# Pair operands rebuilt from a second tensor-engine transpose of the embeddings, with sample-major operand layout, parity-split field order and extra PSUM bank uses

A Trainium2 kernel in raw Bass, reviewed for correctness before it was run.

## The reference

~~~python
import numpy as np
import jax
import jax.numpy as jnp
def _softmax(x, axis=-1):
    return jax.nn.softmax(x, axis=axis)
def _gelu(x):
    return jax.nn.gelu(x, approximate=True)
def _silu(x):
    return jax.nn.silu(x)
def _sigmoid(x):
    return jax.nn.sigmoid(x)
def _layernorm(x, axis=-1, eps=1e-05):
    m = jnp.mean(x, axis=axis, keepdims=True)
    v = jnp.var(x, axis=axis, keepdims=True)
    return (x - m) / jnp.sqrt(v + eps)
def _scatter_add(tgt, idx, src, axis=0):
    return tgt.at[idx].add(src)
def _segment_sum(src, seg, n):
    return jax.ops.segment_sum(src, seg, n)
kernel_name = 'mk_rec_standalone_d1_rec_r8_9939aa'
def setup_inputs(seed: int=0):
    np.random.seed(seed)
    _w = jnp.asarray
    def _rec_inputs():
        import jax
        import jax.numpy as jnp
        _rk = jax.random.key(seed)
        r_x_dense = -0.00338568 + 1.0005 * jax.random.normal(jax.random.fold_in(_rk, 1), (1024, 13), jnp.float32)
        r_x_sparse = jnp.stack([jax.random.randint(jax.random.fold_in(jax.random.fold_in(_rk, 2), 0), (1024,), 6, 49999, jnp.int32), jax.random.randint(jax.random.fold_in(jax.random.fold_in(_rk, 2), 1), (1024,), 4, 49989, jnp.int32), jax.random.randint(jax.random.fold_in(jax.random.fold_in(_rk, 2), 2), (1024,), 0, 49999, jnp.int32), jax.random.randint(jax.random.fold_in(jax.random.fold_in(_rk, 2), 3), (1024,), 0, 49991, jnp.int32), jax.random.randint(jax.random.fold_in(jax.random.fold_in(_rk, 2), 4), (1024,), 1, 49996, jnp.int32), jax.random.randint(jax.random.fold_in(jax.random.fold_in(_rk, 2), 5), (1024,), 1, 6250, jnp.int32), jax.random.randint(jax.random.fold_in(jax.random.fold_in(_rk, 2), 6), (1024,), 0, 49994, jnp.int32), jax.random.randint(jax.random.fold_in(jax.random.fold_in(_rk, 2), 7), (1024,), 6, 49999, jnp.int32), jax.random.randint(jax.random.fold_in(jax.random.fold_in(_rk, 2), 8), (1024,), 0, 6250, jnp.int32), jax.random.randint(jax.random.fold_in(jax.random.fold_in(_rk, 2), 9), (1024,), 5, 49999, jnp.int32), jax.random.randint(jax.random.fold_in(jax.random.fold_in(_rk, 2), 10), (1024,), 2, 49994, jnp.int32), jax.random.randint(jax.random.fold_in(jax.random.fold_in(_rk, 2), 11), (1024,), 5, 49997, jnp.int32), jax.random.randint(jax.random.fold_in(jax.random.fold_in(_rk, 2), 12), (1024,), 0, 49999, jnp.int32), jax.random.randint(jax.random.fold_in(jax.random.fold_in(_rk, 2), 13), (1024,), 1, 49998, jnp.int32), jax.random.randint(jax.random.fold_in(jax.random.fold_in(_rk, 2), 14), (1024,), 1, 49994, jnp.int32), jax.random.randint(jax.random.fold_in(jax.random.fold_in(_rk, 2), 15), (1024,), 2, 6250, jnp.int32), jax.random.randint(jax.random.fold_in(jax.random.fold_in(_rk, 2), 16), (1024,), 4, 49999, jnp.int32), jax.random.randint(jax.random.fold_in(jax.random.fold_in(_rk, 2), 17), (1024,), 0, 6250, jnp.int32), jax.random.randint(jax.random.fold_in(jax.random.fold_in(_rk, 2), 18), (1024,), 1, 49998, jnp.int32), jax.random.randint(jax.random.fold_in(jax.random.fold_in(_rk, 2), 19), (1024,), 1, 49998, jnp.int32), jax.random.randint(jax.random.fold_in(jax.random.fold_in(_rk, 2), 20), (1024,), 2, 49998, jnp.int32), jax.random.randint(jax.random.fold_in(jax.random.fold_in(_rk, 2), 21), (1024,), 2, 49995, jnp.int32), jax.random.randint(jax.random.fold_in(jax.random.fold_in(_rk, 2), 22), (1024,), 3, 49998, jnp.int32), jax.random.randint(jax.random.fold_in(jax.random.fold_in(_rk, 2), 23), (1024,), 2, 49997, jnp.int32), jax.random.randint(jax.random.fold_in(jax.random.fold_in(_rk, 2), 24), (1024,), 9, 6250, jnp.int32), jax.random.randint(jax.random.fold_in(jax.random.fold_in(_rk, 2), 25), (1024,), 2, 49993, jnp.int32)], axis=1)
        return (r_x_dense, r_x_sparse)
    r_x_dense, r_x_sparse = _rec_inputs()
    def _L0_rec_setup():
        import jax, jax.numpy as jnp
        import numpy as np
        N_DENSE = 13
        N_FIELDS = 26
        VOCAB = 6250
        K = 64
        BATCH = 2048
        HID = N_FIELDS * (N_FIELDS - 1) // 2 + N_FIELDS * K + N_DENSE
        key = jax.random.key(seed)
        ks = jax.random.split(key, 7)
        x_dense = jax.random.normal(ks[0], (BATCH, N_DENSE), dtype=jnp.float32)
        x_sparse = jax.random.randint(ks[1], (BATCH, N_FIELDS), 0, VOCAB)
        lim_e = np.sqrt(6.0 / (VOCAB + K))
        emb_tables = jax.random.uniform(ks[2], (N_FIELDS, VOCAB, K), minval=-lim_e, maxval=lim_e, dtype=jnp.float32)
        lim1 = np.sqrt(1.0 / HID)
        w1 = jax.random.uniform(ks[3], (HID, HID), minval=-lim1, maxval=lim1, dtype=jnp.float32)
        b1 = jax.random.uniform(ks[4], (HID,), minval=-lim1, maxval=lim1, dtype=jnp.float32)
        w2 = jax.random.uniform(ks[5], (HID, 1), minval=-lim1, maxval=lim1, dtype=jnp.float32)
        b2 = jax.random.uniform(ks[6], (1,), minval=-lim1, maxval=lim1, dtype=jnp.float32)
        return {'x_dense': x_dense, 'x_sparse': x_sparse, 'emb_tables': emb_tables, 'w1': w1, 'b1': b1, 'w2': w2, 'b2': b2}
    _L0_rec_all = _L0_rec_setup()
    _L0_rec_in = {k: v for k, v in _L0_rec_all.items() if k in ('emb_tables', 'w1', 'b1', 'w2', 'b2')}
    del _L0_rec_all
    return {'r_x_dense': r_x_dense, 'r_x_sparse': r_x_sparse, 'L0_rec_emb_tables': _L0_rec_in['emb_tables'], 'L0_rec_w1': _L0_rec_in['w1'], 'L0_rec_b1': _L0_rec_in['b1'], 'L0_rec_w2': _L0_rec_in['w2'], 'L0_rec_b2': _L0_rec_in['b2']}
def reference(r_x_dense, r_x_sparse, L0_rec_emb_tables, L0_rec_w1, L0_rec_b1, L0_rec_w2, L0_rec_b2):
    import jax
    import jax.numpy as jnp
    def _L0_rec_ref(x_dense, x_sparse, emb_tables, w1, b1, w2, b2):
        import jax, jax.numpy as jnp
        import numpy as np
        N_DENSE = 13
        N_FIELDS = 26
        VOCAB = 6250
        K = 64
        BATCH = 2048
        HID = N_FIELDS * (N_FIELDS - 1) // 2 + N_FIELDS * K + N_DENSE
        B = x_dense.shape[0]
        field_idx = jnp.arange(N_FIELDS)
        sparse_embed = emb_tables[field_idx[None, :], x_sparse]
        z = sparse_embed.reshape(B, N_FIELDS * K)
        gram = jnp.einsum('bik,bjk->bij', sparse_embed, sparse_embed)
        iu, ju = jnp.triu_indices(N_FIELDS, k=1)
        inner = gram[:, iu, ju]
        dnn_in = jnp.concatenate([x_dense, z, inner], axis=-1)
        h = jax.nn.relu(dnn_in @ w1 + b1)
        out = jax.nn.sigmoid(h @ w2 + b2)
        return out
    y = _L0_rec_ref(r_x_dense, r_x_sparse, L0_rec_emb_tables, L0_rec_w1, L0_rec_b1, L0_rec_w2, L0_rec_b2)
    return y
_drawn_inputs = setup_inputs
def setup_inputs(seed=0):
    import zlib
    import numpy as np
    out = dict(_drawn_inputs(seed))
    spreads = {}
    factors = {'r_x_dense': 5.385,
     'L0_rec_emb_tables': 8.0,
     'L0_rec_w1': 6.286,
     'L0_rec_b1': 8.0,
     'L0_rec_w2': 7.992}
    for name, (base, spread) in spreads.items():
        noise = np.random.default_rng([zlib.crc32(name.encode()), seed]).standard_normal(out[name].shape)
        drawn = base * np.exp(spread * noise) if base else spread * noise
        out[name] = jnp.asarray(drawn.astype(out[name].dtype))
    for name, factor in factors.items():
        out[name] = (out[name] * factor).astype(out[name].dtype)
    return out
~~~

## The kernel before

This version passed the check below.

~~~python
import concourse.bass as bass
from concourse import mybir
from contextlib import ExitStack
def product_interaction_mlp_kernel(nc, x_dense, x_sparse, emb, w1, b1, w2, b2, out):
    fp32 = mybir.dt.float32
    f32r = mybir.dt.float32r
    i32 = mybir.dt.int32
    ALU = mybir.AluOpType
    ACT = mybir.ActivationFunctionType
    AX = mybir.AxisListType
    P = 128
    BATCH, DENSE = x_dense.shape
    FIELDS, VOCAB, K = emb.shape
    HID = w1.shape[0]
    TILES = BATCH // P
    GROUP = 2
    PAIRS = FIELDS * (FIELDS - 1) // 2
    FP = FIELDS // 2
    TAIL = PAIRS + DENSE + 1
    TT = -(-TAIL // P)
    KT = FP + TT
    LAST = TAIL - (TT - 1) * P
    HALVES = 2
    CW = [502, 500]
    HW = sum(CW)
    HSTEP = HID - HW
    BATCHES = [(0, 3), (3, 4), (7, 4), (11, FP - 11)]
    QUAD = 32
    SIDES = 4
    APART = P // SIDES
    GB = 4
    GBANKS = APART // GB
    RAW = 4
    SPL = 6
    ALONE = 11
    WARM_UP = 48
    LEAD = 4
    XS = 4
    STEPS = HALVES * TILES // GROUP
    TURN = [(0, k, [t]) for t in range(GROUP) for k in range(ALONE)]
    TURN += [(0, k, list(range(GROUP))) for k in range(ALONE, KT)]
    for n in range(1, STEPS):
        TURN += [(n, k, [n // HALVES * GROUP + b for b in range(GROUP)]) for k in range(KT)]
    TURNS = len(TURN)
    PLAN = [
        ([-1, 2, 6, 10], [0.5, 3.5, 7.5, 10.1],
         [10.6, 10.6, 10.6, 10.6, 10.6, 10.6, 10.6, 10.6], [12.5], [13.5]),
        ([10.8, 13, 16, 19], [11.6, 14.5, 18.5, 21.1],
         [21.5, 21.5, 21.5, 21.5, 21.6, 21.6, 21.6, 21.6], [22.8], [23.7]),
        ([22.8, 22.9, 24.9, 26.9], [24.3, 26, 27, 29],
         [30.1, 30.1, 31.1, 31.1, 32.1, 32.1, 32.1, 32.1], [33.1], [35.5]),
        ([37, 37.5, 40.5, 41.5], [40, 40, 42, 43],
         [44.5, 44.5, 45.5, 45.5, 46.5, 46.5, 47.5, 47.5], [48.5], [51]),
        ([50, 52, 54, 56], [51.5, 53.5, 55.5, 57.5],
         [58.5, 58.5, 59.5, 59.5, 60.5, 60.5, 61.5, 61.5], [62.5], [63.5]),
        ([64, 66, 68, 70], [65.5, 67.5, 69.5, 71.5],
         [72.5, 72.5, 73.5, 73.5, 74.5, 74.5, 75.5, 75.5], [76.9], [79.5]),
        ([79, 81, 83, 85], [80.5, 82.5, 84.5, 86.5],
         [87.5, 87.5, 88.5, 88.5, 89.5, 89.5, 90.5, 90.5], [91.5], [92.5]),
        ([92, 94, 96, 98], [93.5, 95.5, 97.5, 99.4],
         [100.6, 100.6, 101.6, 101.6, 102.6, 102.6, 103.6, 103.6], [104.5], [105.5]),
    ]
    WARM = [(2.1, 5), (6.1, 5), (10.2, 9), (12.2, 1), (13.1, 5), (17.1, 4), (20.1, 6), (21.1, 5),
            (23.2, 8)]
    plan = [(int(10 * u + 0.5), t, "TOGRX".index(kind), q, kind)
            for t, tile_plan in enumerate(PLAN) for kind, places in zip("TOGRX", tile_plan)
            for q, u in enumerate(places)]
    plan += [(int(10 * u + 0.5), TILES + i, len("TOGRX"), n, "W") for i, (u, n) in enumerate(WARM)]
    EARLY, LATE = {}, {}
    for u, t, _, q, kind in sorted(plan):
        (EARLY if u % 10 < 5 else LATE).setdefault(u // 10, []).append((kind, t, q))
    FIRST = -1
    ORDER = [e for u in range(FIRST, TURNS) for e in EARLY.get(u, []) + LATE.get(u, [])]
    def count(kinds, event):
        return sum(e[0] in kinds for e in ORDER[:ORDER.index(event) + 1])
    USES = [e for e in ORDER if e[0] not in "OR"]
    BANKS = 4
    def bank(event):
        return side[USES.index(event) % BANKS]
    def placed(q, s):
        quad = (APART * s + GB * q) // QUAD
        m0 = GB * q % QUAD
        return slice(QUAD * quad, QUAD * (quad + 1)), slice(m0, m0 + GB)
    emb_rows = emb.rearrange("f v k -> (f v) k")
    def row_of(i):
        return sum(FIELDS - 1 - m for m in range(i))
    with ExitStack() as ctx:
        def sb(name, shape, dt):
            return ctx.enter_context(nc.sbuf_tensor(name, shape, dt))
        def pb(name):
            return ctx.enter_context(nc.psum_tensor(name, [P, 512], fp32))
        def sem(name):
            return ctx.enter_context(nc.semaphore(name))
        idx = sb("idx", [P, TILES, FIELDS], i32)
        wrap = sb("wrap", [P, TILES, FIELDS], i32)
        base = sb("base", [P, TILES, FIELDS], i32)
        ident = sb("ident", [P, P], fp32)
        dense = sb("dense", [P, TILES, DENSE], fp32)
        w2b = sb("w2b", [P, HALVES, HW], fp32)
        b2b = sb("b2b", [TILES, 1], fp32)
        z = sb("z", [P, 2, FIELDS * K], fp32)
        x_hi = sb("x_hi", [P, XS, KT, P], f32r)
        x_lo = sb("x_lo", [P, XS, KT, P], f32r)
        pair_u = sb("pair_u", [P, SIDES, QUAD, APART], f32r)
        pair_v = sb("pair_v", [P, FIELDS, P], f32r)
        gram = sb("gram", [P, QUAD, FIELDS], fp32)
        square = sb("square", [P, FIELDS, QUAD], fp32)
        tail = sb("tail", [P, TT * P], fp32)
        w_raw = sb("w_raw", [P, RAW, HW], fp32)
        w_hi = sb("w_hi", [P, SPL, HW], f32r)
        w_lo = sb("w_lo", [P, SPL, HW], f32r)
        weighed = sb("weighed", [P, 2, 512], fp32)
        parts = sb("parts", [P, TILES * 2 * HALVES], fp32)
        logits = sb("logits", [P, TILES], fp32)
        y = sb("y", [TILES, P], fp32)
        acc = [pb(f"acc{j}") for j in range(4)]
        side = [pb(f"side{j}") for j in range(BANKS)]
        idx_in = sem("idx_in")
        dense_in = sem("dense_in")
        w2_in = sem("w2_in")
        b2_in = sem("b2_in")
        w_in = [sem(f"w_in{j}") for j in range(RAW)]
        base_done = sem("base_done")
        ident_zero = sem("ident_zero")
        ident_done = sem("ident_done")
        idx_step = sem("idx_step")
        idx_done = sem("idx_done")
        w2_zero = sem("w2_zero")
        gathered = [[sem(f"gathered{z}_{q}") for q in range(len(BATCHES))] for z in range(2)]
        transposed = sem("transposed")
        x_hi_done = sem("x_hi_done")
        x_lo_done = sem("x_lo_done")
        pairs_act = sem("pairs_act")
        pairs_dve = sem("pairs_dve")
        gram_made = sem("gram_made")
        gram_act = sem("gram_act")
        gram_dve = sem("gram_dve")
        pad_zero = sem("pad_zero")
        turned = sem("turned")
        tail_done = sem("tail_done")
        w_hi_done = sem("w_hi_done")
        w_lo_done = sem("w_lo_done")
        w_used = sem("w_used")
        acc_made = sem("acc_made")
        acc_read = sem("acc_read")
        sum_done = sem("sum_done")
        y_made = sem("y_made")
        y_done = sem("y_done")
        out_done = sem("out_done")
        block = ctx.enter_context(nc.Block())
        def ahead(u):
            return [m for m in range(2, TURNS) if max(m - LEAD, 0) == u]
        def last_of(n):
            return max(u for u in range(TURNS) if TURN[u][0] == n)
        def gram_counts(n):
            return (n + 1) // 2, n // 2
        def raw_count(m):
            return 16 * sum(3 if TURN[i][1] == KT - 1 else 1 for i in range(m % RAW, m + 1, RAW))
        @block.sync
        def _(sp):
            sp.dma_start(idx[:], x_sparse.rearrange("(t p) f -> p t f", p=P)).then_inc(idx_in, 16)
            def load_piece(m):
                k, h = TURN[m][1], TURN[m][0] % HALVES
                cols, slot = slice(h * HSTEP, h * HSTEP + HW), m % RAW
                if m >= RAW:
                    sp.wait_ge(w_lo_done, m - RAW + 1)
                if k < KT - 1:
                    r = DENSE + P * k
                    sp.dma_start(w_raw[:, slot, :], w1[r:r + P, cols]).then_inc(w_in[slot], 16)
                else:
                    n = PAIRS - (TT - 1) * P
                    sp.dma_start(w_raw[0:n, slot, :], w1[HID - n:HID, cols]).then_inc(w_in[slot], 16)
                    sp.dma_start(w_raw[n:n + DENSE, slot, :], w1[0:DENSE, cols]).then_inc(w_in[slot], 16)
                    sp.dma_start(w_raw[n + DENSE:LAST, slot, :],
                                 b1[cols].unsqueeze(0)).then_inc(w_in[slot], 16)
            for m in range(LEAD):
                if m >= 2:
                    sp.wait_ge(w_lo_done, m - 1)
                load_piece(m)
            sp.dma_start(dense[:], x_dense.rearrange("(t p) d -> p t d", p=P)).then_inc(dense_in, 16)
            sp.wait_ge(w2_zero, 1)
            for h in range(HALVES):
                o = 2 if h else 0
                sp.dma_start(w2b[:, h, o:HW],
                             w2[h * HSTEP + o:h * HSTEP + HW, :].rearrange("n o -> o n")
                             .broadcast_to([P, HW - o])).then_inc(w2_in, 16)
            sp.dma_start(b2b[:], b2.unsqueeze(0).broadcast_to([TILES, 1])).then_inc(b2_in, 16)
            for m in range(LEAD, TURNS):
                load_piece(m)
            sp.wait_ge(y_done, 1)
            sp.dma_start(out.rearrange("(t p) o -> t (p o)", p=P), y[:]).then_inc(out_done, 16)
            sp.wait_ge(out_done, 16)
        @block.gpsimd
        def _(pool):
            nc.gpsimd.iota(base[:], pattern=[[0, TILES], [VOCAB, FIELDS]], base=0,
                           channel_multiplier=0).then_inc(base_done, 1)
            nc.gpsimd.memset(ident[:], 0.0).then_inc(ident_zero, 1)
            pool.wait_ge(ident_zero, 1)
            nc.gpsimd.affine_select(out=ident[:], in_=ident[:], compare_op=ALU.not_equal, fill=1.0, base=0,
                                    pattern=[[-1, P]], channel_multiplier=1).then_inc(ident_done, 1)
            pool.wait_ge(idx_done, 1)
            for t in range(TILES):
                for q, (first, n) in enumerate(BATCHES):
                    if t >= 2:
                        pool.wait_ge(transposed, count("TX", ("T", t - 2, q)))
                    for f in range(2 * first, 2 * (first + n)):
                        pool.indirect_dma_start(
                            out=z[:, t % 2, K * f:K * (f + 1)], out_offset=None, in_=emb_rows,
                            in_offset=bass.IndirectOffsetOnAxis(ap=idx[:, t, f:f + 1], axis=0),
                        ).then_inc(gathered[t % 2][q], 16)
        @block.tensor
        def _(pe):
            def bank_free(event):
                u = USES.index(event)
                if u >= BANKS:
                    kind, t, q = USES[u - BANKS]
                    if kind == "G" and q % 2 == 0:
                        pe.wait_ge(gram_act, gram_counts(GBANKS * t + q + 1)[0])
                    elif kind == "G":
                        pe.wait_ge(gram_dve, gram_counts(GBANKS * t + q + 1)[1])
                    elif kind in "TX":
                        pe.wait_ge(x_lo_done, count("TX", (kind, t, q)))
            def keep_warm(t, n):
                bank_free(("W", t, n))
                for _ in range(n):
                    nc.tensor.matmul(bank(("W", t, n))[:, 0:P], ident[:], ident[:], start=True, stop=True)
            def transpose_z(t, q):
                first, n = BATCHES[q]
                pe.wait_ge(gathered[t % 2][q], 16 * 2 * n * (t // 2 + 1))
                bank_free(("T", t, q))
                for j in range(n):
                    last = nc.tensor.transpose(bank(("T", t, q))[:, P * j:P * (j + 1)],
                                               z[:, t % 2, P * (first + j):P * (first + j + 1)], ident[:])
                last.then_inc(transposed, 1)
            def pair_products(t, q):
                if q == 0:
                    if t == 0:
                        pe.wait_ge(pad_zero, 1)
                    pe.wait_ge(pairs_act, len(BATCHES) * (t + 1))
                    pe.wait_ge(pairs_dve, len(BATCHES) * (t + 1))
                bank_free(("G", t, q))
                wide = SIDES * FIELDS
                for g in range(GB):
                    b = GB * q + g
                    last = nc.tensor.matmul(
                        bank(("G", t, q))[0:SIDES * QUAD, wide * g:wide * (g + 1)],
                        pair_u[:, :, :, b].rearrange("p s f -> p (s f)"),
                        pair_v[:, :, b:P:APART].rearrange("p f s -> p s f"), start=True, stop=True)
                last.then_inc(gram_made, 1)
            def transpose_tail(t):
                pe.wait_ge(tail_done, t + 1)
                bank_free(("X", t, 0))
                for j in range(TT):
                    last = nc.tensor.transpose(bank(("X", t, 0))[:, P * j:P * (j + 1)],
                                               tail[:, P * j:P * (j + 1)], ident[:])
                last.then_inc(transposed, 1)
            def multiply(m):
                (n, k, tiles), slot = TURN[m], m % SPL
                rows = LAST if k == KT - 1 else P
                event = [("T", q) for q, (first, _) in enumerate(BATCHES) if k == first]
                event += [("X", 0)] if k == FP else []
                def wait_x(done, t):
                    for kind, q in event:
                        pe.wait_ge(done, count("TX", (kind, t, q)))
                def chunk(c, t):
                    j = GROUP * c + t % GROUP
                    cols = slice(sum(CW[:c]), sum(CW[:c + 1]))
                    return j, acc[j][:, 0:CW[c]], w_hi[0:rows, slot, cols], w_lo[0:rows, slot, cols]
                def low_part(c, t):
                    j, o, wh, _ = chunk(c, t)
                    last = nc.tensor.matmul(o, x_lo[0:rows, t % XS, k, :], wh, start=False,
                                            stop=k == KT - 1)
                    if k == KT - 1 and j < len(acc) - 1:
                        last.then_inc(acc_made, 1)
                    return last
                pe.wait_ge(w_hi_done, m + 1)
                pe.wait_ge(w_lo_done, m + 1)
                for c in range(2):
                    for t in tiles:
                        j, o, wh, wl = chunk(c, t)
                        if k == 0 and n >= 1:
                            pe.wait_ge(acc_read, len(acc) * (n - 1) + j + 1)
                        if c == 0:
                            wait_x(x_hi_done, t)
                        hi = x_hi[0:rows, t % XS, k, :]
                        nc.tensor.matmul(o, hi, wh, start=k == 0, stop=False)
                        nc.tensor.matmul(o, hi, wl, start=False, stop=False)
                        if k == KT - 1:
                            last = low_part(c, t)
                if k < KT - 1:
                    for c in range(2):
                        for t in tiles:
                            if c == 0:
                                wait_x(x_lo_done, t)
                            last = low_part(c, t)
                last.then_inc(w_used, 1)
            PARTS = {"T": transpose_z, "G": pair_products, "R": lambda t, q: None,
                     "X": lambda t, _: transpose_tail(t), "O": lambda t, q: None, "W": keep_warm}
            pe.wait_ge(ident_done, 1)
            for _ in range(WARM_UP):
                nc.tensor.matmul(side[0][:, 0:P], ident[:], ident[:], start=True, stop=True)
            for u in range(FIRST, TURNS):
                if u >= 0:
                    multiply(u)
                for kind, t, q in EARLY.get(u, []) + LATE.get(u, []):
                    PARTS[kind](t, q)
            pe.wait_ge(sum_done, 1)
            nc.tensor.transpose(side[0][0:TILES, 0:P], logits[:], ident[:]).then_inc(y_made, 1)
        @block.scalar
        def _(act):
            def split_piece(m):
                slot = m % SPL
                rows = LAST if TURN[m][1] == KT - 1 else P
                act.wait_ge(w_in[m % RAW], raw_count(m))
                if m >= SPL:
                    act.wait_ge(w_used, m - SPL + 1)
                nc.scalar.copy(w_hi[0:rows, slot, :], w_raw[0:rows, m % RAW, :]).then_inc(w_hi_done, 1)
            def high_z(t, q):
                first, n = BATCHES[q]
                act.wait_ge(transposed, count("TX", ("T", t, q)))
                nc.scalar.copy(x_hi[:, t % XS, first:first + n, :].rearrange("p k b -> p (k b)"),
                               bank(("T", t, q))[:, 0:n * P]).then_inc(x_hi_done, 1)
            def pair_operands(t, q):
                first, n = BATCHES[q]
                if q == 0 and t >= 1:
                    act.wait_ge(gram_made, GBANKS * t)
                act.wait_ge(x_hi_done, count("TX", ("T", t, q)))
                for par in range(2):
                    f = slice(2 * first + par, 2 * (first + n), 2)
                    high = x_hi[K * par:K * (par + 1), t % XS, first:first + n, :].bitcast(fp32)
                    nc.scalar.mul(pair_v[0:K, f, :], high, 0.5)
                    last = nc.scalar.copy(pair_u[0:K, :, f, :].rearrange("p s f b -> p f s b"),
                                          high.rearrange("p f (s b) -> p f s b", s=SIDES))
                last.then_inc(pairs_act, 1)
            def read_pairs(t, q):
                if q % 2 == 0:
                    if q == 0 and t >= 1:
                        act.wait_ge(turned, t)
                    act.wait_ge(gram_made, GBANKS * t + q + 1)
                    for s in range(SIDES):
                        of = bank(("G", t, q))[QUAD * s:QUAD * (s + 1), 0:SIDES * FIELDS * GB]
                        rows, at = placed(q, s)
                        last = nc.scalar.copy(
                            gram[rows, at, :],
                            of.rearrange("p (m j) -> p m j", m=GB)[:, :, FIELDS * s:FIELDS * (s + 1)])
                    last.then_inc(gram_act, 1)
            def high_tail(t):
                act.wait_ge(transposed, count("TX", ("X", t, 0)))
                nc.scalar.copy(x_hi[:, t % XS, FP:KT, :].rearrange("p k b -> p (k b)"),
                               bank(("X", t, 0))[:, 0:TT * P]).then_inc(x_hi_done, 1)
            PARTS = {"T": high_z, "O": pair_operands, "G": read_pairs, "R": lambda t, q: None,
                     "W": lambda t, q: None,
                     "X": lambda t, _: high_tail(t)}
            for m in range(2):
                split_piece(m)
            for u in range(FIRST, TURNS):
                for kind, t, q in EARLY.get(u, []):
                    PARTS[kind](t, q)
                for m in ahead(u):
                    split_piece(m)
                for kind, t, q in LATE.get(u, []):
                    PARTS[kind](t, q)
            act.wait_ge(b2_in, 16)
            act.wait_ge(y_made, 1)
            nc.scalar.activation(y[:], side[0][0:TILES, 0:P], ACT.Sigmoid, bias=b2b[:]).then_inc(y_done, 1)
        @block.vector
        def _(dve):
            dve.wait_ge(idx_in, 16)
            nc.vector.tensor_scalar(wrap[:], idx[:], 0, VOCAB, ALU.is_lt, ALU.mult).then_inc(idx_step, 1)
            dve.wait_ge(idx_step, 1)
            nc.vector.tensor_tensor(idx[:], idx[:], wrap[:], ALU.add).then_inc(idx_step, 1)
            dve.wait_ge(idx_step, 2)
            nc.vector.tensor_scalar(idx[:], idx[:], VOCAB - 1, 0, ALU.min, ALU.max).then_inc(idx_step, 1)
            dve.wait_ge(idx_step, 3)
            dve.wait_ge(base_done, 1)
            nc.vector.tensor_tensor(idx[:], idx[:], base[:], ALU.add).then_inc(idx_done, 1)
            nc.vector.memset(tail[:, TAIL:TT * P], 0.0)
            nc.vector.memset(tail[:, TAIL - 1:TAIL], 1.0)
            nc.vector.memset(w2b[:, 1, 0:2], 0.0).then_inc(w2_zero, 1)
            nc.vector.memset(pair_u[:, :, FIELDS:QUAD, :].bitcast(fp32), 0.0).then_inc(pad_zero, 1)
            def split_piece(m):
                slot = m % SPL
                rows = LAST if TURN[m][1] == KT - 1 else P
                dve.wait_ge(w_hi_done, m + 1)
                nc.vector.tensor_tensor(w_lo[0:rows, slot, :], w_raw[0:rows, m % RAW, :],
                                        w_hi[0:rows, slot, :], ALU.subtract).then_inc(w_lo_done, 1)
            def low_z(t, q):
                first, n = BATCHES[q]
                flat = "p k b -> p (k b)"
                dve.wait_ge(x_hi_done, count("TX", ("T", t, q)))
                nc.vector.tensor_tensor(x_lo[:, t % XS, first:first + n, :].rearrange(flat),
                                        bank(("T", t, q))[:, 0:n * P],
                                        x_hi[:, t % XS, first:first + n, :].rearrange(flat),
                                        ALU.subtract).then_inc(x_lo_done, 1)
            def pair_operands(t, q):
                first, n = BATCHES[q]
                if q == 0 and t >= 1:
                    dve.wait_ge(gram_made, GBANKS * t)
                dve.wait_ge(x_lo_done, count("TX", ("T", t, q)))
                for par in range(2):
                    f = slice(2 * first + par, 2 * (first + n), 2)
                    part = slice(K * par, K * (par + 1))
                    low = x_lo[part, t % XS, first:first + n, :]
                    nc.vector.tensor_copy(pair_u[K:2 * K, :, f, :].rearrange("p s f b -> p f s b"),
                                          low.rearrange("p f (s b) -> p f s b", s=SIDES))
                    last = nc.vector.tensor_copy(pair_v[K:2 * K, f, :],
                                                 x_hi[part, t % XS, first:first + n, :])
                last.then_inc(pairs_dve, 1)
            def read_pairs(t, q):
                if q % 2 == 1:
                    if q == 1 and t >= 1:
                        dve.wait_ge(turned, t)
                    dve.wait_ge(gram_made, GBANKS * t + q + 1)
                    for s in range(SIDES):
                        of = bank(("G", t, q))[QUAD * s:QUAD * (s + 1), 0:SIDES * FIELDS * GB]
                        rows, at = placed(q, s)
                        last = nc.vector.tensor_copy(
                            gram[rows, at, :],
                            of.rearrange("p (m j) -> p m j", m=GB)[:, :, FIELDS * s:FIELDS * (s + 1)])
                    last.then_inc(gram_dve, 1)
            def make_tail(t):
                if t == 0:
                    dve.wait_ge(dense_in, 16)
                dve.wait_ge(gram_act, gram_counts(GBANKS * (t + 1))[0])
                dve.wait_ge(gram_dve, gram_counts(GBANKS * (t + 1))[1])
                nc.vector.transpose(square[:], gram[:].rearrange("p m j -> p j m")).then_inc(turned, 1)
                nc.vector.tensor_copy(tail[:, PAIRS:PAIRS + DENSE], dense[:, t, :])
                dve.wait_ge(turned, t + 1)
                for i in range(FIELDS - 1):
                    last = nc.vector.tensor_tensor(tail[:, row_of(i):row_of(i + 1)],
                                                   square[:, i, i + 1:FIELDS],
                                                   square[:, i + 1:FIELDS, i], ALU.add)
                last.then_inc(tail_done, 1)
            def low_tail(t):
                flat = "p k b -> p (k b)"
                dve.wait_ge(x_hi_done, count("TX", ("X", t, 0)))
                nc.vector.tensor_tensor(x_lo[:, t % XS, FP:KT, :].rearrange(flat),
                                        bank(("X", t, 0))[:, 0:TT * P],
                                        x_hi[:, t % XS, FP:KT, :].rearrange(flat),
                                        ALU.subtract).then_inc(x_lo_done, 1)
            def second_layer(n):
                h = n % HALVES
                if n == 0:
                    dve.wait_ge(w2_in, 32)
                for c, w in enumerate(CW):
                    for b in range(GROUP):
                        j = GROUP * c + b
                        if j < len(acc) - 1:
                            dve.wait_ge(acc_made, (len(acc) - 1) * n + j + 1)
                        else:
                            dve.wait_ge(w_used, last_of(n) + 1)
                        if len(acc) * n + j >= 2:
                            dve.wait_ge(acc_read, len(acc) * n + j - 1)
                        at, col = sum(CW[:c]), 4 * (n // HALVES * GROUP + b) + 2 * h + c
                        nc.vector.scalar_tensor_tensor(
                            out=weighed[:, j % 2, 0:w], in0=acc[j][:, 0:w], scalar=0.0,
                            in1=w2b[:, h, at:at + w], op0=ALU.max, op1=ALU.mult,
                            accum_out=parts[:, col:col + 1]).then_inc(acc_read, 1)
            PARTS = {"T": low_z, "O": pair_operands, "G": read_pairs, "R": lambda t, _: make_tail(t),
                     "W": lambda t, q: None,
                     "X": lambda t, _: low_tail(t)}
            for m in range(2):
                split_piece(m)
            for u in range(FIRST, TURNS):
                if u >= 0 and u == last_of(TURN[u][0]):
                    second_layer(TURN[u][0])
                for kind, t, q in EARLY.get(u, []):
                    PARTS[kind](t, q)
                for m in ahead(u):
                    split_piece(m)
                for kind, t, q in LATE.get(u, []):
                    PARTS[kind](t, q)
            dve.wait_ge(acc_read, len(acc) * STEPS)
            nc.vector.tensor_reduce(out=logits[:], in_=parts[:].rearrange("p (t c) -> p t c", c=4),
                                    axis=AX.X, op=ALU.add).then_inc(sum_done, 1)
_INS = ['r_x_dense', 'r_x_sparse', 'L0_rec_emb_tables', 'L0_rec_w1', 'L0_rec_b1', 'L0_rec_w2', 'L0_rec_b2']
_OUTS = [((1024, 1), 'float32')]
def kernel(**inputs):
    import numpy as _np
    import concourse.bacc as _bacc
    from concourse import mybir as _mybir
    from concourse.bass_utils import run_bass_kernel_spmd as _run
    nc = _bacc.Bacc("TRN2", target_bir_lowering=False, num_devices=1)
    arrays, args = {}, []
    for name in _INS:
        a = _np.ascontiguousarray(inputs[name])
        arrays[f"in_{name}_dram"] = a
        args.append(nc.dram_tensor(f"in_{name}_dram", a.shape, _mybir.dt.from_np(a.dtype), kind="ExternalInput").ap())
    for i, (shape, dtype) in enumerate(_OUTS):
        dt = _mybir.dt.from_np(_np.dtype(dtype))
        args.append(nc.dram_tensor(f"out_{i}_dram", shape, dt, kind="ExternalOutput").ap())
    product_interaction_mlp_kernel(nc, *args)
    r = _run(nc, [arrays], core_ids=[0])
    return r.results[0]["out_0_dram"]
~~~

## The change

The pairwise-product stage now gets its operands from its own transposes of `z` into a PSUM bank, with the columns interleaved so that copies out of the bank run through adjacent fields. `pair_u` and `pair_v` become `[P, APART, SIDES, QUAD]`, so each product matmul reads two dense 128-column operands. Fields sit in parity halves of 16 places, with zeroed pads, and the order is undone when the Gram blocks are evacuated and block-transposed. New semaphores `pairs_turned` and `pairs_hi` carry the added hand-offs.

~~~diff
--- before.py
+++ after.py
@@ -72,9 +72,9 @@
     FIRST = -1
     ORDER = [e for u in range(FIRST, TURNS) for e in EARLY.get(u, []) + LATE.get(u, [])]
     def count(kinds, event):
         return sum(e[0] in kinds for e in ORDER[:ORDER.index(event) + 1])
-    USES = [e for e in ORDER if e[0] not in "OR"]
+    USES = [e for e in ORDER if e[0] != "R"]
     BANKS = 4
     def bank(event):
         return side[USES.index(event) % BANKS]
     def placed(q, s):
@@ -100,10 +100,10 @@
         b2b = sb("b2b", [TILES, 1], fp32)
         z = sb("z", [P, 2, FIELDS * K], fp32)
         x_hi = sb("x_hi", [P, XS, KT, P], f32r)
         x_lo = sb("x_lo", [P, XS, KT, P], f32r)
-        pair_u = sb("pair_u", [P, SIDES, QUAD, APART], f32r)
-        pair_v = sb("pair_v", [P, FIELDS, P], f32r)
+        pair_u = sb("pair_u", [P, APART, SIDES, QUAD], f32r)
+        pair_v = sb("pair_v", [P, APART, SIDES, QUAD], f32r)
         gram = sb("gram", [P, QUAD, FIELDS], fp32)
         square = sb("square", [P, FIELDS, QUAD], fp32)
         tail = sb("tail", [P, TT * P], fp32)
         w_raw = sb("w_raw", [P, RAW, HW], fp32)
@@ -129,9 +129,11 @@
         gathered = [[sem(f"gathered{z}_{q}") for q in range(len(BATCHES))] for z in range(2)]
         transposed = sem("transposed")
         x_hi_done = sem("x_hi_done")
         x_lo_done = sem("x_lo_done")
+        pairs_hi = sem("pairs_hi")
         pairs_act = sem("pairs_act")
+        pairs_turned = sem("pairs_turned")
         pairs_dve = sem("pairs_dve")
         gram_made = sem("gram_made")
         gram_act = sem("gram_act")
         gram_dve = sem("gram_dve")
@@ -153,8 +155,21 @@
         def last_of(n):
             return max(u for u in range(TURNS) if TURN[u][0] == n)
         def gram_counts(n):
             return (n + 1) // 2, n // 2
+        def spot(pairs, k, par, q):
+            first, n = BATCHES[q]
+            at = QUAD // 2 * par + first
+            return pairs[k:k + K, :, :, at:at + n].rearrange("p m s f -> p s m f")
+        def turned_pairs(t, q, par):
+            n = BATCHES[q][1]
+            return bank(("O", t, q))[K * par:K * (par + 1), 0:n * P].rearrange(
+                "p (s m f) -> p s m f", s=SIDES, f=n)
+        def wanted(t, q, s):
+            of = bank(("G", t, q))[QUAD * s:QUAD * (s + 1), :].rearrange("p (m c) -> p m c", c=P)
+            of = of[:, :, QUAD * s:QUAD * (s + 1)].rearrange("p m (r k) -> p m r k", r=2)
+            rows, at = placed(q, s)
+            return gram[rows, at, :].rearrange("p m (k r) -> p m r k", r=2), of[:, :, :, 0:FP]
         def raw_count(m):
             return 16 * sum(3 if TURN[i][1] == KT - 1 else 1 for i in range(m % RAW, m + 1, RAW))
         @block.sync
         def _(sp):
@@ -201,9 +216,9 @@
             pool.wait_ge(idx_done, 1)
             for t in range(TILES):
                 for q, (first, n) in enumerate(BATCHES):
                     if t >= 2:
-                        pool.wait_ge(transposed, count("TX", ("T", t - 2, q)))
+                        pool.wait_ge(pairs_turned, len(BATCHES) * (t - 2) + q + 1)
                     for f in range(2 * first, 2 * (first + n)):
                         pool.indirect_dma_start(
                             out=z[:, t % 2, K * f:K * (f + 1)], out_offset=None, in_=emb_rows,
                             in_offset=bass.IndirectOffsetOnAxis(ap=idx[:, t, f:f + 1], axis=0),
@@ -217,8 +232,11 @@
                     if kind == "G" and q % 2 == 0:
                         pe.wait_ge(gram_act, gram_counts(GBANKS * t + q + 1)[0])
                     elif kind == "G":
                         pe.wait_ge(gram_dve, gram_counts(GBANKS * t + q + 1)[1])
+                    elif kind == "O":
+                        pe.wait_ge(pairs_act, len(BATCHES) * t + q + 1)
+                        pe.wait_ge(pairs_dve, len(BATCHES) * t + q + 1)
                     elif kind in "TX":
                         pe.wait_ge(x_lo_done, count("TX", (kind, t, q)))
             def keep_warm(t, n):
                 bank_free(("W", t, n))
@@ -231,22 +249,28 @@
                 for j in range(n):
                     last = nc.tensor.transpose(bank(("T", t, q))[:, P * j:P * (j + 1)],
                                                z[:, t % 2, P * (first + j):P * (first + j + 1)], ident[:])
                 last.then_inc(transposed, 1)
+            def transpose_pairs(t, q):
+                first, n = BATCHES[q]
+                bank_free(("O", t, q))
+                turned_out = bank(("O", t, q))[:, 0:n * P].rearrange("p (b k) -> p k b", k=n)
+                for j in range(n):
+                    last = nc.tensor.transpose(turned_out[:, j, :],
+                                               z[:, t % 2, P * (first + j):P * (first + j + 1)], ident[:])
+                last.then_inc(pairs_turned, 1)
             def pair_products(t, q):
                 if q == 0:
                     if t == 0:
                         pe.wait_ge(pad_zero, 1)
                     pe.wait_ge(pairs_act, len(BATCHES) * (t + 1))
                     pe.wait_ge(pairs_dve, len(BATCHES) * (t + 1))
                 bank_free(("G", t, q))
-                wide = SIDES * FIELDS
                 for g in range(GB):
-                    b = GB * q + g
                     last = nc.tensor.matmul(
-                        bank(("G", t, q))[0:SIDES * QUAD, wide * g:wide * (g + 1)],
-                        pair_u[:, :, :, b].rearrange("p s f -> p (s f)"),
-                        pair_v[:, :, b:P:APART].rearrange("p f s -> p s f"), start=True, stop=True)
+                        bank(("G", t, q))[:, P * g:P * (g + 1)],
+                        pair_u[:, GB * q + g, :, :].rearrange("p s f -> p (s f)"),
+                        pair_v[:, GB * q + g, :, :].rearrange("p s f -> p (s f)"), start=True, stop=True)
                 last.then_inc(gram_made, 1)
             def transpose_tail(t):
                 pe.wait_ge(tail_done, t + 1)
                 bank_free(("X", t, 0))
@@ -294,9 +318,9 @@
                                 wait_x(x_lo_done, t)
                             last = low_part(c, t)
                 last.then_inc(w_used, 1)
             PARTS = {"T": transpose_z, "G": pair_products, "R": lambda t, q: None,
-                     "X": lambda t, _: transpose_tail(t), "O": lambda t, q: None, "W": keep_warm}
+                     "X": lambda t, _: transpose_tail(t), "O": transpose_pairs, "W": keep_warm}
             pe.wait_ge(ident_done, 1)
             for _ in range(WARM_UP):
                 nc.tensor.matmul(side[0][:, 0:P], ident[:], ident[:], start=True, stop=True)
             for u in range(FIRST, TURNS):
@@ -323,27 +347,24 @@
             def pair_operands(t, q):
                 first, n = BATCHES[q]
                 if q == 0 and t >= 1:
                     act.wait_ge(gram_made, GBANKS * t)
-                act.wait_ge(x_hi_done, count("TX", ("T", t, q)))
+                act.wait_ge(pairs_turned, len(BATCHES) * t + q + 1)
                 for par in range(2):
-                    f = slice(2 * first + par, 2 * (first + n), 2)
-                    high = x_hi[K * par:K * (par + 1), t % XS, first:first + n, :].bitcast(fp32)
-                    nc.scalar.mul(pair_v[0:K, f, :], high, 0.5)
-                    last = nc.scalar.copy(pair_u[0:K, :, f, :].rearrange("p s f b -> p f s b"),
-                                          high.rearrange("p f (s b) -> p f s b", s=SIDES))
-                last.then_inc(pairs_act, 1)
+                    high = nc.scalar.copy(spot(pair_u, 0, par, q), turned_pairs(t, q, par))
+                high.then_inc(pairs_hi, 1)
+                act.wait_ge(pairs_hi, len(BATCHES) * t + q + 1)
+                for par in range(2):
+                    half = nc.scalar.mul(spot(pair_v, 0, par, q), spot(pair_u, 0, par, q).bitcast(fp32), 0.5)
+                half.then_inc(pairs_act, 1)
             def read_pairs(t, q):
                 if q % 2 == 0:
                     if q == 0 and t >= 1:
                         act.wait_ge(turned, t)
                     act.wait_ge(gram_made, GBANKS * t + q + 1)
                     for s in range(SIDES):
-                        of = bank(("G", t, q))[QUAD * s:QUAD * (s + 1), 0:SIDES * FIELDS * GB]
-                        rows, at = placed(q, s)
-                        last = nc.scalar.copy(
-                            gram[rows, at, :],
-                            of.rearrange("p (m j) -> p m j", m=GB)[:, :, FIELDS * s:FIELDS * (s + 1)])
+                        to, of = wanted(t, q, s)
+                        last = nc.scalar.copy(to, of)
                     last.then_inc(gram_act, 1)
             def high_tail(t):
                 act.wait_ge(transposed, count("TX", ("X", t, 0)))
                 nc.scalar.copy(x_hi[:, t % XS, FP:KT, :].rearrange("p k b -> p (k b)"),
@@ -376,9 +397,12 @@
             nc.vector.tensor_tensor(idx[:], idx[:], base[:], ALU.add).then_inc(idx_done, 1)
             nc.vector.memset(tail[:, TAIL:TT * P], 0.0)
             nc.vector.memset(tail[:, TAIL - 1:TAIL], 1.0)
             nc.vector.memset(w2b[:, 1, 0:2], 0.0).then_inc(w2_zero, 1)
-            nc.vector.memset(pair_u[:, :, FIELDS:QUAD, :].bitcast(fp32), 0.0).then_inc(pad_zero, 1)
+            for pairs in (pair_u, pair_v):
+                pads = pairs[:].bitcast(fp32).rearrange("p m s (r k) -> p (m s) r k", r=2)
+                last = nc.vector.memset(pads[:, :, :, FP:], 0.0)
+            last.then_inc(pad_zero, 1)
             def split_piece(m):
                 slot = m % SPL
                 rows = LAST if TURN[m][1] == KT - 1 else P
                 dve.wait_ge(w_hi_done, m + 1)
@@ -395,36 +419,30 @@
             def pair_operands(t, q):
                 first, n = BATCHES[q]
                 if q == 0 and t >= 1:
                     dve.wait_ge(gram_made, GBANKS * t)
-                dve.wait_ge(x_lo_done, count("TX", ("T", t, q)))
+                dve.wait_ge(pairs_hi, len(BATCHES) * t + q + 1)
                 for par in range(2):
-                    f = slice(2 * first + par, 2 * (first + n), 2)
-                    part = slice(K * par, K * (par + 1))
-                    low = x_lo[part, t % XS, first:first + n, :]
-                    nc.vector.tensor_copy(pair_u[K:2 * K, :, f, :].rearrange("p s f b -> p f s b"),
-                                          low.rearrange("p f (s b) -> p f s b", s=SIDES))
-                    last = nc.vector.tensor_copy(pair_v[K:2 * K, f, :],
-                                                 x_hi[part, t % XS, first:first + n, :])
+                    nc.vector.tensor_tensor(spot(pair_u, K, par, q), turned_pairs(t, q, par),
+                                            spot(pair_u, 0, par, q), ALU.subtract)
+                    last = nc.vector.tensor_copy(spot(pair_v, K, par, q), spot(pair_u, 0, par, q))
                 last.then_inc(pairs_dve, 1)
             def read_pairs(t, q):
                 if q % 2 == 1:
                     if q == 1 and t >= 1:
                         dve.wait_ge(turned, t)
                     dve.wait_ge(gram_made, GBANKS * t + q + 1)
                     for s in range(SIDES):
-                        of = bank(("G", t, q))[QUAD * s:QUAD * (s + 1), 0:SIDES * FIELDS * GB]
-                        rows, at = placed(q, s)
-                        last = nc.vector.tensor_copy(
-                            gram[rows, at, :],
-                            of.rearrange("p (m j) -> p m j", m=GB)[:, :, FIELDS * s:FIELDS * (s + 1)])
+                        to, of = wanted(t, q, s)
+                        last = nc.vector.tensor_copy(to, of)
                     last.then_inc(gram_dve, 1)
             def make_tail(t):
                 if t == 0:
                     dve.wait_ge(dense_in, 16)
                 dve.wait_ge(gram_act, gram_counts(GBANKS * (t + 1))[0])
                 dve.wait_ge(gram_dve, gram_counts(GBANKS * (t + 1))[1])
-                nc.vector.transpose(square[:], gram[:].rearrange("p m j -> p j m")).then_inc(turned, 1)
+                nc.vector.transpose(square[:].rearrange("p j (k r) -> p j r k", r=2),
+                                    gram[:].rearrange("p (r m) j -> p j r m", r=2)).then_inc(turned, 1)
                 nc.vector.tensor_copy(tail[:, PAIRS:PAIRS + DENSE], dense[:, t, :])
                 dve.wait_ge(turned, t + 1)
                 for i in range(FIELDS - 1):
                     last = nc.vector.tensor_tensor(tail[:, row_of(i):row_of(i + 1)],
~~~

## The check

The check is the build for the chip, then a run in the instruction-level simulator with its race detector on. The run must end, and the outputs must be finite and agree with the reference within bounds. The ways it can end:

A. it passes
B. a data race: two accesses to the same memory (SBUF, PSUM or DRAM) that nothing orders, a PSUM bank conflict among them
C. a semaphore race: a wait that different increments can meet, or an increment or clear that is not ordered with a wait and can change what the wait sees
D. deadlock or hang: instructions wait on each other for ever, whether the build finds the cycle, the simulator stops, or the run times out
E. NaN or inf turns up in an output or on the way
F. wrong values: finite, but they differ from the reference by more than the check allows
G. a read of memory that was never written or still holds another tile's data, or an access out of bounds
H. the build refuses the kernel: no space, an operand or instruction that the hardware rules do not allow, or a check of the builder such as low-precision accumulation
I. the chip stops the program with an error

## The review, before the run

**PSUM banks.** `USES` now includes the `O` events, so the rotation over four banks had to be redone.
- The sequence starts T00 b0, O00 b1, T01 b2, W b3, O01 b0, T02 b1, W b2, O02 b3, T03 b0, O03 b1, W b2. G0,0 to G0,7 follow on b3, b0, b1, b2 and round again, then T10 b3, O10 b0.
- `bank_free` covers each kind of previous user. For `O` it waits on both `pairs_act` and `pairs_dve` at `len(BATCHES) * t + q + 1`.
- A previous `W` needs no wait, because the tensor engine had already waited for any consumer before it.
- Inside an `O` bank, ACT waits on `pairs_turned` and copies both halves. DVE reads only after `pairs_hi`, so the two never read the bank together.
- The closing transpose into `side[0]` follows `sum_done`, which follows every bank reader.

**z reuse.** The gather for tile t waits for `pairs_turned` at `4(t-2)+q+1`. In `PLAN`, every T(t,q) precedes O(t,q), and O events run in (t,q) order (10.1 < 11.6, 21.1 < 24.3, 43 < 51.5). The one wait therefore covers both transposes that read `z`.

**pair_u and pair_v.**
- ACT writes partitions 0–63 and waits on its own `pairs_hi` before `mul` reads `pair_u` back.
- DVE writes partitions 64–127 and reads 0–63 after `pairs_hi`.
- PE waits for both counts at `4(t+1)` and for `pad_zero`.
- The next tile's writes wait for `gram_made >= 8t` on both engines.
- ACT's O(0,3) writes places 11–12 and 27–28. DVE may still be reading places 7–10 and 23–26 of O(0,2) on the same partitions, and nothing orders the two. The elements are disjoint though interleaved, so only a detector working on bounding ranges would object.

**Deadlock.** Order each turn as multiply, second layer, early events, split, late events. Every wait then points backwards:
- `split_piece(u+4)` needs `multiply(u-2)`.
- G(t,0) needs O(t,3), which comes earlier (10.1 before 10.6, 21.1 before 21.5, 29 before 30.1).
- T(t+2) needs O(t).

**Layout.**
- The transpose puts sample b, pair j at column `b*n + j`, and b = 32s + m matches `"p (s m f) -> p s m f"`.
- Field 2k+r is placed at 16r+k. The matmul gives rows 32s+16r+k, and `wanted` takes the same-side block and stores its columns back as 2k+r.
- The block transpose reads m in natural order, because `(r m)` only splits it. It writes row 16r+k to `square` at 2k+r. So `square[b, j, i]` is G[i, j], and `make_tail` is still right.

**Uninitialised reads.** Places 13–15 and 29–31 of both operands are zeroed on all 128 partitions. The batches fill 0–12 and 16–28. All 32 rows and 26 columns of `gram` are written, so no NaN reaches the transpose.

**Numerics.** 0.5·hi·hi + lo·hi, summed with its mirror, is the same split as before.

**Operands and space.**
- The new copies have three free dimensions. The older ACT and DVE copies already had three. The Trainium skill's page "DVE: scalar operands, raw-bit mode, write accounting and state across instructions" gives the tensor-tensor layout three 3-D patterns.
- For `par=1` the subtract starts at partition 64 in PSUM and 0 in SBUF. The Trainium skill's page "VectorE: DVE Perf Modes" says the compiler back end compares only SBUF inputs, and just one input is in SBUF.
- SBUF totals about 200,150 bytes per partition, 3 KiB more than before. That is under the roughly 208 KiB that the Trainium skill's page "SBUF — State Buffer" leaves usable.
- Four product matmuls of 128 columns fill exactly one 512-column bank.

**Least trusted place.** `nc.vector.transpose` now takes four-axis patterns whose last axis is 16 rather than 32. The result is right if 32-element blocks are taken over the flattened free axes. A builder check on the last axis would refuse it, and a different blocking rule would give wrong values. The interleaved ACT and DVE accesses to `pair_u` come second.

Chances: A 80%, B 5%, C 1%, D 2%, E 1%, F 3%, G 1%, H 6%, I 1%.

Forecast: A

## The result

The version passed the check. It also gave the right result on a Trainium2 chip.

## Which parts matter

Each of these was run through the same check:

- the change without its part at lines 242 to 334 (from `wide = SIDES * FIELDS`) of the kernel before: was refused by the build ("IndexError: slice (Some(0), Some(128), Some(32)) for dimension 2 is out of range [0, 4] for [128, 32, 4, 32] /   line 512, in kernel: product_interaction_mlp_kernel(nc, *args) /   line 226, in product_interaction_mlp_kernel: @block.tensor")
- the change without its part at lines 341 to 380 (from `of = bank(("G", t, q))[QUAD * s:QUAD * (s + 1), 0:SIDES * FIELDS * GB]`) of the kernel before: was refused by the build ("IndexError: slice (Some(26), Some(32), None) for dimension 2 is out of range [0, 4] for [128, 32, 4, 32] /   line 510, in kernel: product_interaction_mlp_kernel(nc, *args) /   line 390, in product_interaction_mlp_kernel: @block.vector")

## Why

The check passed and the chip gave the right result, so the account below explains why the code holds. Both runs with a part left out stopped in the build. No run removed a single wait, so every slip named here is not run.

**The bank of an `O` event.** Adding `O` to `USES` gives the second transposes real PSUM banks. Counted in `USES` from 0, O(0,0) is use 1 on bank 1 and T(0,2) is use 5 on the same bank. `bank_free` makes the tensor engine wait there for `pairs_act` and `pairs_dve` at `len(BATCHES) * t + q + 1`, which is 1 on each. ACT raises `pairs_act` after its `mul`, with no regard to DVE, whose subtract also reads the bank. The `pairs_dve` count therefore guards the bank; it also implies that ACT's copies are done, since DVE waits for `pairs_hi` first. For T(0,2) the subtract is also covered by the wait of `multiply(6)` on `w_lo_done`, because DVE splits piece 6 after O(0,0). The warm-up matmuls at turn 21 are use 32 on bank 0, after O(1,2) as use 28, and there no other wait holds the tensor engine behind the subtract.

**ACT and DVE on one bank.** ACT's two copies read the bank, and the second raises `pairs_hi`. DVE waits for `pairs_hi` before its subtract, and ACT's later `mul` reads only SBUF. The two engines therefore never read the bank together. The same count guards ACT's read-back of `pair_u` through `act.wait_ge(pairs_hi, ...)`.

**The life of `z`.** `z` now has a second reader, so the gather waits on `pairs_turned` at `len(BATCHES) * (t - 2) + q + 1`. T(t,q) comes before O(t,q) in `PLAN`, and the O events run in (t,q) order. One wait thus covers both reads. Had the wait on `transposed` stayed, nothing would have held the gather for tile 2 behind O(0,q).

**Operands used again.** `pair_u` and `pair_v` are single buffers. At q = 0 both writers wait for `gram_made` at `GBANKS * t`, that is, 8 for tile 1. G(0,7) stands at 10.6 and O(1,0) at 11.6, so that wait looks backwards. The products wait for four `pairs_act` and four `pairs_dve` counts per tile, and at first for `pad_zero`.

**Layout.** The transposes write column `b*n + j`, and `turned_pairs` reads it as `(s m f)` with 32 samples per side. Field 2k+r goes to place 16r+k. `wanted` puts the column order back through `(k r)`. The output pattern of `nc.vector.transpose` puts the row order back. Dropping either reordering would leave finite numbers for wrong pairs.

**Pads.** Batches fill places 0–12 and 16–28. The memset through `pads[:, :, :, FP:]` zeroes 13–15 and 29–31 in both tensors on all partitions. `pair_v` needs it too, since all 32 of its places are now streamed.

**What the runs with a part left out show.** Restoring the part from `wide = SIDES * FIELDS` gives an IndexError on "slice (Some(0), Some(128), Some(32))" in `@block.tensor`. That fits the old `pair_v[:, :, b:P:APART]` meeting an axis of 4. Restoring the part from line 341 gives "slice (Some(26), Some(32), None)" in `@block.vector`, which fits the old memset of `FIELDS:QUAD`. Both show that these parts must move with the layout. They say nothing of the semaphores or the values.

**Not settled.** In tile 0, ACT's writes for O(0,3) and DVE's reads of `pair_u` for O(0,2) are not ordered. They touch interleaved but disjoint elements, such as places 11–12 against 7–10. The pass does not tell whether the detector compares exact elements or whether the two never met.

## On a chip

Two engines on one PSUM bank and quadrant at once are what the Trainium skill's page "PSUM — Partial Sum Buffer" says the chip does not arbitrate but reports as an error. The reported chip result was right. That every bank hand-off is ordered rests on the waits in the code.

## The review in hindsight

The forecast of A was right. The step that decided it was the recount of `USES`, followed by the check of `bank_free` for each kind of previous user, together with the finding that the `z` gather's single wait on `pairs_turned` covers both transposes. The layout trace through place 16r+k, `wanted` and the block transpose closed most of the risk of wrong values, and left the blocking rule open.

The place named as least trusted, `nc.vector.transpose` with four-axis patterns ending in 16, was built, agreed with the reference and was right on the chip. The premise of blocks over the flattened free axes is consistent with that result.

The deadlock paragraph says "Every wait then points backwards" and then shows only three cases. It does not trace the new waits of `bank_free` on an `O` event. They do point backwards, since ACT and DVE handle the events in the same order and their earlier work waits on no tensor-engine work issued after that point, but the text leaves that to the reader.

## What to carry to other kernels

When a stage gets a read of its own from a buffer that another stage already read, move the buffer's reuse wait to a count that every reader precedes, and check the order in the schedule with numbers. When a stage joins a rotation of PSUM banks, recount the rotation and give the new kind a wait that covers every engine that reads its bank. When a layout is permuted, follow one index from its write to its last use, and zero the pads of every operand that is now read in full.
